# Segment-sum matmuls moved from fp32 to float32r with high and low halves of y, a four-slot row ring, six PSUM banks for the y phase, and a re-laid SBUF arena

A Trainium2 kernel in raw Bass, reviewed for correctness before it was run.

## The reference

~~~python
import numpy as np
import jax
import jax.numpy as jnp
def _softmax(x, axis=-1):
    return jax.nn.softmax(x, axis=axis)
def _gelu(x):
    return jax.nn.gelu(x, approximate=True)
def _silu(x):
    return jax.nn.silu(x)
def _sigmoid(x):
    return jax.nn.sigmoid(x)
def _layernorm(x, axis=-1, eps=1e-05):
    m = jnp.mean(x, axis=axis, keepdims=True)
    v = jnp.var(x, axis=axis, keepdims=True)
    return (x - m) / jnp.sqrt(v + eps)
def _scatter_add(tgt, idx, src, axis=0):
    return tgt.at[idx].add(src)
def _segment_sum(src, seg, n):
    return jax.ops.segment_sum(src, seg, n)
kernel_name = 'mk_gnn_ffn_d1_gnn_r8_7a94a8'
def setup_inputs(seed: int=0):
    np.random.seed(seed)
    _w = jnp.asarray
    def _rec_inputs():
        import jax
        import jax.numpy as jnp
        _gk = jax.random.key(seed)
        x = -0.0003713 + 1 * jax.random.normal(jax.random.fold_in(_gk, 1), (6250, 256), jnp.float32)
        src = jax.random.randint(jax.random.fold_in(_gk, 2), (100000,), 0, 6250, jnp.int32)
        dst = jnp.minimum((6250 * jax.random.uniform(jax.random.fold_in(_gk, 3), (100000,)) ** 2.0).astype(jnp.int32), 49999)
        _o = jnp.argsort(dst, stable=True)
        src = src[_o]
        dst = dst[_o]
        return (x, src, dst)
    x, src, dst = _rec_inputs()
    def _L0_gnn_setup():
        import jax, jax.numpy as jnp
        import numpy as np
        N, E, D_IN, D_OUT = (6250, 200000, 256, 256)
        key = jax.random.key(seed)
        k1, k2, k3, k4, k5, k6 = jax.random.split(key, 6)
        x = jax.random.normal(k1, (N, D_IN), dtype=jnp.float32)
        edge_index = jax.random.randint(k2, (2, E), 0, N, dtype=jnp.int64)
        s = 1.0 / np.sqrt(D_IN)
        W1 = jax.random.uniform(k3, (D_OUT, D_IN), minval=-s, maxval=s, dtype=jnp.float32)
        b1 = jax.random.uniform(k4, (D_OUT,), minval=-s, maxval=s, dtype=jnp.float32)
        W2 = jax.random.uniform(k5, (D_OUT, D_IN), minval=-s, maxval=s, dtype=jnp.float32)
        b2 = jax.random.uniform(k6, (D_OUT,), minval=-s, maxval=s, dtype=jnp.float32)
        return {'x': x, 'W1': W1, 'b1': b1, 'W2': W2, 'b2': b2, 'edge_index': edge_index}
    _L0_gnn_all = _L0_gnn_setup()
    _L0_gnn_in = {k: v for k, v in _L0_gnn_all.items() if k in ('W1', 'b1', 'W2', 'b2')}
    del _L0_gnn_all
    def _L0_ffn_setup():
        import jax, jax.numpy as jnp
        import numpy as np
        B, S, D, H, E, K = (8, 1024, 256, 1024, 8, 2)
        key = jax.random.key(seed)
        ks = jax.random.split(key, 7)
        s_in = 1.0 / np.sqrt(D)
        s_hid = 1.0 / np.sqrt(H)
        return {'x': jax.random.normal(ks[0], (B, S, D), dtype=jnp.float32), 'Wg': jax.random.uniform(ks[1], (E, D), jnp.float32, -s_in, s_in), 'bg': jax.random.uniform(ks[2], (E,), jnp.float32, -s_in, s_in), 'W1': jax.random.uniform(ks[3], (E, H, D), jnp.float32, -s_in, s_in), 'b1': jax.random.uniform(ks[4], (E, H), jnp.float32, -s_in, s_in), 'W2': jax.random.uniform(ks[5], (E, D, H), jnp.float32, -s_hid, s_hid), 'b2': jax.random.uniform(ks[6], (E, D), jnp.float32, -s_hid, s_hid)}
    _L0_ffn_all = _L0_ffn_setup()
    _L0_ffn_in = {k: v for k, v in _L0_ffn_all.items() if k in ('Wg', 'bg', 'W1', 'b1', 'W2', 'b2')}
    del _L0_ffn_all
    return {'x': x, 'src': src, 'dst': dst, 'L0_gnn_W1': _L0_gnn_in['W1'], 'L0_gnn_b1': _L0_gnn_in['b1'], 'L0_gnn_W2': _L0_gnn_in['W2'], 'L0_gnn_b2': _L0_gnn_in['b2'], 'L0_ffn_Wg': _L0_ffn_in['Wg'], 'L0_ffn_bg': _L0_ffn_in['bg'], 'L0_ffn_W1': _L0_ffn_in['W1'], 'L0_ffn_b1': _L0_ffn_in['b1'], 'L0_ffn_W2': _L0_ffn_in['W2'], 'L0_ffn_b2': _L0_ffn_in['b2']}
def reference(x, src, dst, L0_gnn_W1, L0_gnn_b1, L0_gnn_W2, L0_gnn_b2, L0_ffn_Wg, L0_ffn_bg, L0_ffn_W1, L0_ffn_b1, L0_ffn_W2, L0_ffn_b2):
    import jax
    import jax.numpy as jnp
    def _L0_gnn_ref(x, W1, b1, W2, b2, edge_index):
        import jax, jax.numpy as jnp
        import numpy as np
        N, E, D_IN, D_OUT = (6250, 200000, 256, 256)
        dst = edge_index[0]
        nbr = edge_index[1]
        n = x.shape[0]
        agg = jax.ops.segment_sum(x[nbr], dst, num_segments=n)
        cnt = jax.ops.segment_sum(jnp.ones((nbr.shape[0],), x.dtype), dst, num_segments=n)
        mean = agg / jnp.maximum(cnt, 1.0)[:, None]
        return x @ W1.T + b1 + mean @ W2.T + b2
    def _L0_ffn_ref(x, Wg, bg, W1, b1, W2, b2):
        import jax, jax.numpy as jnp
        import numpy as np
        B, S, D, H, E, K = (8, 1024, 256, 1024, 8, 2)
        gate_scores = jnp.einsum('bsd,ed->bse', x, Wg) + bg
        topk_scores, topk_idx = jax.lax.top_k(gate_scores, K)
        topk_probs = jax.nn.softmax(topk_scores, axis=-1)
        combine = jnp.sum(topk_probs[..., None] * jax.nn.one_hot(topk_idx, E, dtype=x.dtype), axis=-2)
        out = jnp.zeros_like(x)
        for e in range(E):
            h = jax.nn.relu(jnp.einsum('bsd,hd->bsh', x, W1[e]) + b1[e])
            y = jnp.einsum('bsh,dh->bsd', h, W2[e]) + b2[e]
            out = out + combine[..., e:e + 1] * y
        return out
    edge_index = jnp.stack([src, dst])
    x = x + _L0_gnn_ref(_layernorm(x, axis=-1), L0_gnn_W1, L0_gnn_b1, L0_gnn_W2, L0_gnn_b2, edge_index)
    x = x + _L0_ffn_ref(_layernorm(x, axis=-1)[None], L0_ffn_Wg, L0_ffn_bg, L0_ffn_W1, L0_ffn_b1, L0_ffn_W2, L0_ffn_b2)[0]
    return x
_drawn_inputs = setup_inputs
def setup_inputs(seed=0):
    import zlib
    import numpy as np
    out = dict(_drawn_inputs(seed))
    spreads = {}
    factors = {'L0_ffn_b1': 6.405, 'L0_ffn_b2': 5.036}
    for name, (base, spread) in spreads.items():
        noise = np.random.default_rng([zlib.crc32(name.encode()), seed]).standard_normal(out[name].shape)
        drawn = base * np.exp(spread * noise) if base else spread * noise
        out[name] = jnp.asarray(drawn.astype(out[name].dtype))
    for name, factor in factors.items():
        out[name] = (out[name] * factor).astype(out[name].dtype)
    return out
~~~

## The kernel before

This version passed the check below.

Parts that the change does not touch are left out, as marked.

~~~python
from contextlib import ExitStack
import concourse.bass as bass
from concourse import mybir
ALU = mybir.AluOpType
ACT = mybir.ActivationFunctionType
AX = mybir.AxisListType
F32 = mybir.dt.float32
F16 = mybir.dt.float16
I32 = mybir.dt.int32
ENG = mybir.EngineType
P = 128
N = 6250
D = 256
DK = D // P
H = 1024
HB = H // P
E = 8
K = 2
EDGES = 100000
NT = -(-N // P)
TAIL = N - (NT - 1) * P
U = 7
NB = NT // U
NP = NT * P
W = D + 1
EPS = 1e-5
EP = 125
EC = EDGES // EP
COLS = [128, 176, 240, 256]
NG = len(COLS)
COL0 = [sum(COLS[:g]) for g in range(NG + 1)]
HALVES = 2
UNIT = HALVES * P
UNITS = [-(-EP * c // UNIT) for c in COLS]
UNIT0 = [sum(UNITS[:g]) for g in range(NG + 1)]
CH = [HALVES * u for u in UNITS]
SEGS = [-(-(u + NT - 1) // 8) * 8 for u in UNITS]
SEG0 = [sum(SEGS[:g]) for g in range(NG + 1)]
RUN = SEGS[0:NG - 1] + [UNITS[NG - 1] + NT - 1]
ALL = SEG0[NG - 1] + RUN[NG - 1]
CHMAX, UMAX, SMAX = max(CH), max(UNITS), max(SEGS)
COUNTS = 1023
assert SEG0[NG] <= COUNTS
RU = 8
BACK = 4
WIDE = 16
BW = NT + 1
TH = WIDE // 2 * BW
RT = [c // WIDE for c in COLS]
RT0 = [sum(RT[:g]) for g in range(NG + 1)]
OH0 = [2 * a for a in RT0]
PC = 8
BY_ACT = 4
FIRST_PLACED = (33, 50)
PT = [c // PC for c in COLS]
PT0 = [sum(PT[:g]) for g in range(NG + 1)]
OHB = 3
QUAD = 4
SEG_BANKS = (0, 1, 2, 3, 6, 7)
NPS = len(SEG_BANKS)
YB = 12
AHEAD = 10
BY_DVE = 4
LAG = 2
FAR = 4
PB = 3
def parts_of(span):
    a, b = 8 * span // 100, 42 * span // 100
    return (0, a), a + LAG + 1, (a + LAG + 2, b), b + LAG + 1, (b + LAG + 2, span - FAR + LAG)
COUNT, START, RANK, WHERE, PLACE = zip(*(parts_of(n - 16) for n in SEGS[0:NG - 1]))
TABLE = [(r[1] + 6, r[1] + 10, r[1] + 14, n - 15, n - 11, n - 7) for r, n in zip(RANK, SEGS)]
SELF = (4, 118)
PAIRS = -(-NT // 2)
STEPS = 2 * PAIRS + 4
# ... lines 75 to 78 left out
FIRST = UNITS[NG - 1] - 3
DRAIN = FIRST + NT + 18
TINY = 1e-30
assert SELF[1] + 4 <= FIRST
UE = U * E
CHUNK = [0, 14, 35, 42, 49]
NCH = len(CHUNK) - 1
LATE = 35
TC = 7
RX = 3
NA = 10
RING3 = SEG0[NG - 1] + FIRST
RANKED = 32
LATE_BESIDE = {0: range(35, 37), 1: range(37, 42), 2: range(42, 47), 3: range(47, 49)}
TAKEN = (3, 8)
def bank_of(n):
    return SEG_BANKS[n % NPS] if n < RING3 else (n - RING3) % 3
def free_after(n):
    return n - NPS + 1 if n < RING3 else max(RING3, n - 3 + 1)
NOWHERE = 1 << 20
T = 128
TT = T // P
def most_blocks(n, buckets, size):
    return (n + buckets * (size - 1)) // size
TILES = most_blocks(K * N, E, T)
SLOTS = (TILES + TILES % 2) * T
SC = SLOTS // P
PAIRED = TILES // 2
COLS_E = K * NT
TX = -(-COLS_E // TC)
FB = CHUNK[1]
COLS_A = K * FB
TA = COLS_A // TC
SB = SC - NA
# ... lines 113 to 115 left out
class Count:
    def __init__(self):
        self.k = 0
    def value(self):
        return self.k
    def up(self):
        self.k += 1
        return self.k
def share(window, total, k):
    a, b = window
    if not a <= k < b:
        return range(0)
    return range(total * (k - a) // (b - a), total * (k - a + 1) // (b - a))
def gnn_moe(nc, x, xt, src, dst, gw1t, gw2t, gb1, gb2, wgt, bg, w1, b1, w2, b2, out):
    ytab = nc.dram_tensor("ytab", [NP, D], F32, kind="Internal").ap()
    xtab = nc.dram_tensor("xtab", [NP + 1, D], F32, kind="Internal").ap()
    ptab = nc.dram_tensor("ptab", [K * NP, 1], F32, kind="Internal").ap()
    xtab_a = nc.dram_tensor("xtab_a", [FB * P + 1, D], F32, kind="Internal").ap()
    ptab_a = nc.dram_tensor("ptab_a", [COLS_A * P, 1], F32, kind="Internal").ap()
    with ExitStack() as ctx:
        def sb(name, shape, dt=F32):
            return ctx.enter_context(nc.sbuf_tensor(name, shape, dt))
        def sem(name):
            return ctx.enter_context(nc.semaphore(name))
        bank = [ctx.enter_context(nc.psum_tensor(f"bank{i}", [P, 512], F32)) for i in range(8)]
# ... lines 141 to 157 left out
        xT = agg[:, 0:NT * D].rearrange("p (i k n) -> p i k n", i=NB, k=DK)
        xn = sb("xn", [P, U, D])
        total, less_mean, square = (sb(n, [P, NT]) for n in ("total", "less_mean", "square"))
        std = sb("std", [P, NT])
        rstd = sb("rstd", [P, NT])
        eps = sb("eps", [P, 1])
        rcnt = sb("rcnt", [P, NT])
        gw = sb("gw", [P, 2, DK, D])
        gb = sb("gb", [P, 2, D])
        gate_w = sb("gate_w", [P, DK, E])
        gate_b = sb("gate_b", [P, E])
        ROOM = 23100
        arena = sb("arena", [P, ROOM])
        room = [0]
        def take(n, dt=F32):
            a = room[0]
            room[0] += n
            assert room[0] <= ROOM
            v = arena[:, a:a + n]
            return v if dt is F32 else v.bitcast(dt)
        def take16(n):
            return take(-(-n // 2), F16)[:, 0:n]
        rows_flat = take(RU * HALVES * W)
        rows = rows_flat.rearrange("p (r h w) -> p r h w", h=HALVES, w=W)
        free_from = room[0]
        val1 = take(EC)
        blk2 = take16(2 * EC).rearrange("p (c r) -> p c r", r=2)
        val1_2 = take16(2 * COLS[0]).rearrange("p (c r) -> p c r", r=2)
        val2_2 = take16(2 * EC).rearrange("p (c r) -> p c r", r=2)
        shared = room[0]
        oh = [take16(2 * TH) for _ in range(OHB)]
        assert max(4 * CHMAX, 2 * TH) <= room[0] - shared
        val_c = arena[:, shared:shared + P * PC].bitcast(F16)
        excl = arena[:, shared:shared + 2 * TH]
        prod0 = take(2 + 2 * TH)
# ... lines 193 to 198 left out
        pos = take(max(COLS))
        pos_cq = take16(4 * max(COLS)).rearrange("p (k c r) -> p k c r", k=2, r=2)
        shared = room[0]
        ohq = [a.rearrange("p (u q) -> p u q", u=PC) for a in (take16(P * PC), take16(P * PC), ohq_c)]
        val = [a.rearrange("p (u v q) -> p u v q", v=2, q=P) for a in (take16(2 * P * PC), take16(2 * P * PC), val_c)]
        ohc = [a.rearrange("p (u c) -> p u c", u=PC) for a in (take16(CHMAX * PC), take16(CHMAX * PC), ohc_c)]
        src_i, dst_i, tmp_i = (arena[:, shared + k * EC:shared + (k + 1) * EC].bitcast(I32) for k in range(3))
        assert shared + 3 * EC <= room[0]
        free_to = room[0]
        onehot16 = [take16(QUAD * HALVES * P).rearrange("p (k m) -> p k m", m=P) for _ in range(2)]
        onehot = [take(QUAD * HALVES * P).rearrange("p (k h m) -> p k h m", h=HALVES, m=P) for _ in range(2)]
        junk = [onehot[k // 8][:, k % 8 // 2, k % 2].bitcast(F16) for k in range(2 * U)]
        rowidx = [take(CHMAX, I32) for _ in range(2)]
        lane2 = [take16(SMAX * HALVES * 2).rearrange("p (k h r) -> p k h r", h=HALVES, r=2) for _ in range(2)]
        offs, slot = ([take(SMAX, I32) for _ in range(2)] for _ in range(2))
        need = [take(SMAX // 2, I32) for _ in range(2)]
        until = [take(UMAX, I32) for _ in range(2)]
        unit, low, high, picked = (take(SMAX) for _ in range(4))
        lane_of = arena[:, room[0]:room[0] + HALVES * SMAX].rearrange("p (k h) -> p k h", h=HALVES)
        unit_i, slot_t = take(SMAX, I32), take(SMAX, I32)
        lane1 = take(CHMAX)
        laneT = take(HALVES * P).rearrange("p (h q) -> p h q", h=HALVES)
        own_b, step_b = take(P), take(P)
        ge_seg, ge_unit = take(SMAX), take(UMAX)
        c3 = [take(3) for _ in range(2)]
        floor_i = take(2, I32)
        floor_f = take(2)
        edge_b = take(2)
        room[0] = 0
        take(4 * D)
        ybuf = take(YB * D).rearrange("p (u d) -> p u d", d=D)
        room[0] = 0
        hT = take(HB * T).rearrange("p (k n) -> p k n", k=HB)
        xgT = take(2 * DK * T).rearrange("p (b k n) -> p b k n", b=2, k=DK)
        ysb = take(2 * TT * D).rearrange("p (b n d) -> p b n d", b=2, n=TT)
        assert room[0] <= free_from
        room[0] = free_from
        XT = 4
        turned = take(XT * D).rearrange("p (r d) -> p r d", d=D)
        turned2 = turned.rearrange("p (b r) d -> p b (r d)", b=2).rearrange("p b (k n) -> p b k n", k=DK)
        junk2 = take16(2 * D).rearrange("p (r d) -> p r d", d=D)
        prodx_ge = take(max(NT * E, TILES * E // 2))
        score, prodx = (a.rearrange("p (t e) -> p t e", e=E) for a in (take(NT * E), prodx_ge[:, 0:NT * E]))
        sel = [take(NT * E).rearrange("p (t e) -> p t e", e=E) for _ in range(2)]
        both_of, incl_of = take(NT * E), take(NT * E)
        fresh_of = take16(NT * E)
        top = take(K * NT).rearrange("p (k t) -> p k t", k=K)
        ex, chosen = take(NT), take(NT)
# ... lines 247 to 285 left out
        FREED = -(-a // W)
        FREED_X = -(-(a + 2 * TT * D) // W)
        G = range(NG)
        s_const, s_tail0, s_clear, s_src, s_dst, s_w, s_w2t = (sem(n) for n in (
            "consts", "tail_zeroed", "sums_cleared", "src_in", "dst_in", "weights_in", "w2t_in"))
        s_x = [sem(f"x_in{i}") for i in range(NB)]
        s_sumx, s_lm, s_lma, s_sqx, s_std, s_rstd = (sem(n) for n in ("summed", "less_mean", "less_mean_by_act", "squared", "std", "rstd"))
        s_w2s, s_w2c = sem("w2_summed"), sem("w2_centred")
        s_mm, s_y = (sem(n) for n in ("linear_done", "y_copied"))
        s_xt = [sem(f"xt_in{i}") for i in range(NB)]
        s_yst = [sem(f"y_stored{b}") for b in range(3)]
        s_ones = sem("row_ones")
        s_v = sem("vector_steps")
        s_oho, s_ohf, s_s0 = (sem(n) for n in (
            "block_onehots", "block_onehots_used", "starts_ready"))
# ... lines 301 to 341 left out
        def out_bank(j, b):
            return bank[7] if isinstance(j, int) and j < NA else bank[5 + b]
        def loaded(eng, table, a, n, top_value):
            _, at = nc.values_load_multi_w_load_instructions(
                table[0:1, a:a + n], engines=[eng], min_val=0, max_val=top_value,
# ... lines 347 to 349 left out
        @block.sync
        def _(sp):
            sp.dma_start(src_i[0:EP, :], src.rearrange("(p c) -> p c", p=EP)).then_inc(s_src, 16)
            sp.dma_start(dst_i[0:EP, :], dst.rearrange("(p c) -> p c", p=EP)).then_inc(s_dst, 16)
            def store_y(j):
                n = min(4, NT - 4 * j)
                sp.wait_ge(s_y, 4 * j + n)
                b = j % 3
                sp.dma_start(y_v[:, 4 * j:4 * j + n, :], ybuf[:, 4 * b:4 * b + n, :]).then_inc(s_yst[b], 16)
            for i in range(NB):
                full = U if i < NB - 1 else U - 1
                sp.dma_start(node[:, i * U:i * U + full, :], x_v[:, i * U:i * U + full, :]).then_inc(s_x[i], 16)
                if i == 0:
                    sp.dma_start(gw[:, 1], gw2t.rearrange("(k p) n -> p k n", p=P)).then_inc(s_w2t, 16)
                if i == NB - 1:
                    sp.wait_ge(s_tail0, 2)
                last = min((i + 1) * U * P, N) - i * U * P
                sp.dma_start(xT[:, i, :, 0:last], xt_cols[:, :, i * U * P:i * U * P + last]).then_inc(s_xt[i], 16)
                if i == NB - 1:
                    sp.dma_start(node[0:TAIL, NT - 1, :], x[(NT - 1) * P:N, :]).then_inc(s_x[NB - 1], 16)
                if i >= NB - 3:
                    store_y(i - NB + 3)
            sp.dma_start(gw[:, 0], gw1t.rearrange("(k p) n -> p k n", p=P)).then_inc(s_w, 16)
            store_y(3)
            sp.dma_start(gb[:, 0], gb1.rearrange("(a n) -> a n", a=1).to_broadcast([P, D])).then_inc(s_w, 16)
# ... lines 375 to 393 left out
            for v in range(UNIT0[NG]):
                sp.wait_ge(s_row[v % RU], 16 * HALVES * (v // RU + 1))
                sp.sem_inc(s_units)
                if v >= BACK:
# ... lines 398 to 404 left out
            def weights(j, b, first):
# ... lines 406 to 412 left out
                sp.dma_start(w1b[:, b].rearrange("p k h -> p (k h)"),
                             w1[bass.ds(e, 1)].rearrange("e p n -> (e p) n"), cond=new).then_inc(s_w1[b], 16)
                sp.dma_start(b1b[:, b], b1[bass.ds(e, 1)].rearrange("e p n -> (e p) n"), cond=new).then_inc(s_w1[b], 16)
                if not first:
                    sp.wait_ge(s_fo, j - 1)
                    sp.sem_inc(s_pass)
                sp.dma_start(w2b[:, b].rearrange("p k d -> p (k d)"),
                             w2[bass.ds(e, 1)].rearrange("e p n -> (e p) n"), cond=new).then_inc(s_w2[b], 16)
                sp.dma_start(b2b[:, b], b2[bass.ds(e, 1), :].to_broadcast([P, D]), cond=new).then_inc(s_w2[b], 16)
            for j in range(NA):
                weights(j, j % 2, j < 2)
# ... lines 424 to 444 left out
        def _(pool):
# ... lines 446 to 448 left out
            pool.memset(node[:, NT - 1, :], 0.0).then_inc(s_tail0, 1)
            pool.memset(xT[:, NB - 1, :, N - (NB - 1) * U * P:U * P], 0.0).then_inc(s_tail0, 1)
            pool.memset(ones[:, :], 1.0).then_inc(s_const, 1)
            pool.memset(ones16[:, :], 1.0).then_inc(s_const, 1)
# ... lines 453 to 475 left out
            def cleared(i):
                at = slice(i * U, (i + 1) * U)
                pool.wait_ge(s_mm, min((i + 1) * U + 1, NT))
                pool.memset(agg3[:, at, 0:D], 0.0).then_inc(s_clear, 1)
                pool.memset(agg3[:, at, D:W], TINY).then_inc(s_clear, 1)
            for i in range(BY_DVE):
                means(i)
            for i in range(NB):
                cleared(i)
            for b in range(3):
                pool.wait_ge(s_yst[b], 16 * (5 if b == 0 else 4))
            pool.memset(rows[:, :, :, D:W], 1.0).then_inc(s_ones, 1)
            for g in G:
                pool.wait_ge(s_rowtab, g + 1)
                for k in range(UNITS[g]):
                    v = UNIT0[g] + k
                    if v >= RU:
                        pool.wait_ge(s_free, v - RU + 1)
                    for h in range(HALVES):
                        c = HALVES * k + h
                        pool.indirect_dma_start(out=rows[:, v % RU, h, 0:D], out_offset=None, in_=ytab[:, :],
                                                in_offset=bass.IndirectOffsetOnAxis(ap=rowidx[g % 2][:, c:c + 1], axis=0)).then_inc(s_row[v % RU], 16)
            for u in range(U):
                pool.wait_ge(s_xa[u], 16 * (FB // U))
            pool.wait_ge(s_h, FREED_X)
            def fetch(j, b, wait):
                pool.wait_ge(s_gst, j + 1)
# ... lines 503 to 506 left out
                for n in range(TT):
                    pool.indirect_dma_start(out=xg[:, b, n, :], out_offset=None, in_=table[:, :],
                                            in_offset=bass.IndirectOffsetOnAxis(ap=gstage[:, b, n:n + 1], axis=0)).then_inc(s_g2[b], 16)
            def fetch_weights(j, b):
                table = ptab_a if isinstance(j, int) and j < NA else ptab
                pool.wait_ge(s_pst, j + 1)
                pool.sem_inc(s_pass)
                for n in range(TT):
                    pool.indirect_dma_start(out=weight[:, b, n:n + 1], out_offset=None, in_=table[:, :],
                                            in_offset=bass.IndirectOffsetOnAxis(ap=pstage[:, b, n:n + 1], axis=0)).then_inc(s_pg[b], 16)
            def deliver(j, b, landed):
                pool.wait_ge(s_sst, j + 1)
# ... lines 519 to 560 left out
        def _(act):
            act.wait_ge(s_const, 5)
            def mean(t):
                if t % U == 0:
                    act.wait_ge(s_x[t // U], 16 if t // U < NB - 1 else 32)
                act.activation(junk[U + t % U], row_of(t), ACT.Copy, scale=-1.0 / D, accum_out=less_mean[:, t:t + 1]).then_inc(s_lma, 1)
            def squares(t):
                if t >= BY_DVE * U:
                    act.wait_ge(s_lma, t + 1 - BY_DVE * U)
                elif t % U == 0:
                    act.wait_ge(s_lm, t // U + 1)
                act.activation(junk[t % U], row_of(t), ACT.Square, bias=less_mean[:, t:t + 1], accum_out=square[:, t:t + 1]).then_inc(s_sqx, 1)
            def roots(i):
                act.wait_ge(s_sqx, (i + 1) * U)
                at = slice(i * U, (i + 1) * U)
                act.activation(std[:, at], square[:, at], ACT.Sqrt, bias=eps[:, 0:1], scale=1.0 / D).then_inc(s_std, 1)
            def keep_y(t):
                act.wait_ge(s_mm, t + 1)
                if t >= YB:
                    act.wait_ge(s_yst[t // 4 % 3], 16 * (t // YB))
                if t % U == 0:
                    act.wait_ge(s_rstd, t // U + 1)
                act.activation(ybuf[:, t % YB, :], bank[t % 4][:, 0:D], ACT.Copy, scale=rstd[:, t:t + 1]).then_inc(s_y, 1)
            def spread(t):
                if BY_DVE * U <= t + 2 < NT:
                    mean(t + 2)
                squares(t)
                if t % U == U - 1:
                    roots(t // U)
            def scaled_column(g, c):
# ... lines 591 to 596 left out
                at = slice(COL0[g] + c, COL0[g] + c + 1)
                act.activation(val[j % PB][0:EP, u, 0, :], ohq[j % PB][0:EP, u, :], ACT.Copy, scale=val1[0:EP, at]).then_inc(s_va, 1)
            for t in range(AHEAD):
                spread(t)
            for t in range(NT + 1):
                if t + AHEAD < NT:
                    spread(t + AHEAD)
                if t < NT:
                    keep_y(t)
                for c in share(FIRST_PLACED, COLS[0], t + 1):
                    if c % PC < BY_ACT:
                        scaled_column(0, c)
            def lanes_widened(q):
                act.wait_ge(s_oh16, q + 1)
                if q >= 2:
                    act.wait_ge(s_agg, QUAD * (q - 1))
                act.activation(onehot[q % 2].rearrange("p k h m -> p (k h) m"), onehot16[q % 2], ACT.Copy).then_inc(s_oh, 1)
            def turned_in(p):
                if p >= 2:
                    act.wait_ge(s_mm1, p - 1)
                first = 2 * p * P
                n = min(2 * P, N - first)
                act.dma_start(turned2[:, p % 2, :, 0:n], xt_cols[:, :, first:first + n]).then_inc(s_xT1[p % 2], 16)
            def moment(t):
                act.wait_ge(s_h, t + 1)
                act.activation(less_mean[:, t:t + 1], total[:, t:t + 1], ACT.Copy, scale=-1.0 / D).then_inc(s_nm2, 1)
            def spread_h(t):
                act.wait_ge(s_nm2, t + 1)
# ... lines 625 to 627 left out
            def roots_h(i):
                act.wait_ge(s_sq2, (i + 1) * U)
                at = slice(i * U, (i + 1) * U)
                act.activation(std[:, at], square[:, at], ACT.Sqrt, bias=eps[:, 0:1], scale=1.0 / D).then_inc(s_std2, 1)
            def turn_h(t):
                act.wait_ge(s_tr2, t + 1)
                if t >= XT:
                    act.wait_ge(s_gate, t - XT + 1)
                act.activation(turned[:, t % XT, :], bank[4 + t % 2][:, 0:D], ACT.Copy).then_inc(s_xT2, 1)
            def normed(t):
                i, u = t // U, t % U
                act.wait_ge(s_rs2, i + 1)
                if i > 0:
                    act.wait_ge(s_xst[u], 16 * i)
                    act.wait_ge(s_xa[u], 16 * min(i, FB // U))
                act.activation(xn[:, u, :], row_of(t), ACT.Identity, bias=less_mean_scaled[:, t:t + 1], scale=rstd[:, t:t + 1]).then_inc(s_xn2, 1)
            def stored(t):
                act.wait_ge(s_xn2, t + 1)
# ... lines 646 to 655 left out
            def tail(r):
# ... lines 657 to 673 left out
                if r == RANKED + 6:
                    act.wait_ge(s_pT, 1)
                    act.activation(prob_rows[0:COLS_A, :], bank[3][0:COLS_A, 0:P], ACT.Copy).then_inc(s_prow, 1)
                if r == RANKED + 7:
                    act.wait_ge(s_prow, 1)
# ... lines 679 to 689 left out
            def token_rows(j):
                act.wait_ge(s_qx, j + 1)
                if j >= RX:
                    act.wait_ge(s_px, j - RX + 1)
                act.activation(ohqv[j % RX][:, 0:TC], ohqx[j % RX][:, 0:TC], ACT.Copy, scale=part[:, 2:3]).then_inc(s_qv, 1)
            def gstaging(j, b, wait):
                if wait:
                    act.wait_ge(s_ft, j - 1)
                act.activation(gstage[:, b], gidx[:, bass.ds(j * TT, TT)], ACT.Copy).then_inc(s_gst, 1)
            def pstaging(j, b, half):
                if half is not None:
                    act.wait_ge(s_pg[b], 16 * TT * half)
                act.activation(pstage[:, b], pidx[:, bass.ds(j * TT, TT)], ACT.Copy).then_inc(s_pst, 1)
            lanes_widened(0)
            for g in G:
                for k in range(RUN[g]):
                    q = (SEG0[g] + k) // QUAD + 1
                    if k % QUAD == 0 and q < SEG0[NG] // QUAD:
                        lanes_widened(q)
                    if g < 3:
# ... lines 710 to 723 left out
            def sstaging(j, b, half):
                if half is not None:
                    act.wait_ge(s_sc2[b], half * 16 * TT)
                act.activation(sstage[:, b], oidx[:, bass.ds(j * TT, TT)], ACT.Copy).then_inc(s_sst, 1)
            tail(51)
            tail(52)
            gstaging(2, 0, True)
            for j in range(NA):
# ... lines 732 to 736 left out
                if j == 4:
                    act.wait_ge(s_pT, 2)
                    act.wait_ge(s_ptab, 16)
                    act.activation(prob_rows[0:COLS_E, :], bank[4][0:COLS_E, 0:P], ACT.Copy).then_inc(s_prow, 1)
                sstaging(j, b, j // 2 if j >= 2 else None)
                if j + 3 < NA:
# ... lines 743 to 772 left out
        def _(pe):
# ... lines 774 to 839 left out
            def lanes_picked(s):
                pe.wait_ge(s_laneT, s + 1)
                for h in range(HALVES):
                    mm = pe.matmul(misc[:, h * SMAX:h * SMAX + SEGS[s]], laneT[0:UNITS[s], h, :], picked[0:UNITS[s], 0:SEGS[s]], start=True, stop=True, skip_group_check=True)
                mm.then_inc(s_e8, 1)
            def y_part(t):
                i, u = divmod(t, U)
                if t == 0:
                    pe.wait_ge(s_w2c, 1)
                if u == 0:
                    pe.wait_ge(s_xt[i], 16)
                if t >= 4:
                    pe.wait_ge(s_y, t - 3)
                for k in range(DK):
                    mm = pe.matmul(bank[t % 4][:, 0:D], xT[:, i, k, u * P:(u + 1) * P], gw[:, 1, k, :],
                                   start=(k == 0), stop=(k == DK - 1))
                mm.then_inc(s_mm, 1)
            pe.wait_ge(s_w2t, 16)
            for k in range(DK):
                mm = pe.matmul(bank[3][:, 0:D], ones[:, :], gw[:, 1, k, :], start=(k == 0), stop=(k == DK - 1))
            mm.then_inc(s_w2s, 1)
            for t in range(RT[0]):
                count_tile(0, t)
            for t in range(NT + 1):
# ... lines 864 to 869 left out
                if t == 36:
                    segment_bounds(0)
                for c in share(FIRST_PLACED, COLS[0], t):
                    place(0, c)
            lanes_turned(0)
            lanes_picked(0)
            pe.wait_ge(s_ones, 1)
            pe.wait_ge(s_y, NT)
            def self_part(t):
                if t % 2 == 0 and t >= 4:
                    p = t // 2 - 2
                    if p == 0:
                        pe.wait_ge(s_w1c, 2)
                    pe.wait_ge(s_xT1[p % 2], 16 * (p // 2 + 1))
# ... lines 884 to 976 left out
            for g in G:
                for k in range(RUN[g]):
                    n = SEG0[g] + k
                    if k == 0:
                        pe.wait_ge(s_tab, g + 1)
                        pe.sem_inc(s_pass)
                    if k % 16 == 0:
                        m = min(16, SEGS[g] - k)
                        at = loaded(ENG.PE, slot[g % 2], k, m, (RU - 1) * HALVES * W)
                        upto = [n_units & COUNTS for n_units in loaded(ENG.PE, need[g % 2], k // 2, m // 2, UNIT0[NG])]
                    if k % QUAD == 0:
                        pe.wait_ge(s_oh, n // QUAD + 1)
                    if k % 2 == 0:
                        pe.wait_ge(s_units, upto[k % 16 // 2])
                    if n >= NPS:
                        pe.wait_ge(s_sum, free_after(n))
                    pair = rows_flat[:, bass.ds(at[k % 16], HALVES * W)]
                    for h in range(HALVES):
                        mm = pe.matmul(bank[bank_of(n)][:, 0:W], onehot[n // QUAD % 2][:, n % QUAD, h, :], pair[:, h * W:(h + 1) * W],
                                       start=(h == 0), stop=(h == HALVES - 1))
                    mm.then_inc(s_agg, 1)
                    if k >= FAR:
                        placed_beside(g, k - FAR)
                    if k >= LAG:
                        beside(g, k - LAG)
                for k in range(RUN[g] - LAG, RUN[g]):
# ... lines 1003 to 1076 left out
        def _(v):
            n_v = Count()
            def step(ins):
                ins.then_inc(s_v, 1)
                v.wait_ge(s_v, n_v.up())
            def begun(ins):
                ins.then_inc(s_v, 1)
                n_v.up()
            def settle():
                v.wait_ge(s_v, n_v.value())
            def pairs(a, u, n):
                return a.rearrange("p (u a) r -> p u a r", a=1).to_broadcast([EP, u, n // 2, 2])
# ... lines 1089 to 1099 left out
            def starts(s):
                v.wait_ge(s_ohf, OH0[s] + RT[s])
                settle()
                for half, b in enumerate((rank_a, rank_b)):
# ... lines 1104 to 1129 left out
            def positions(s):
                C = COLS[s]
# ... lines 1132 to 1172 left out
            def segment_units(s):
# ... lines 1174 to 1178 left out
                begun(v.scalar_tensor_tensor(out=until[b][0:1, 0:UNITS[s]], in0=misc[0:1, SMAX:SMAX + UNITS[s]], scalar=float(SEG0[s]),
                                             in1=iota_c[0:1, 0:UNITS[s]], op0=ALU.add, op1=ALU.add))
                step(v.tensor_tensor(unit[:, 0:n], iota_c[:, 1:n + 1], misc[:, 0:n], ALU.subtract))
                v.sem_inc(s_unit)
                begun(v.tensor_scalar(picked[0:UNITS[s], 0:n], unit[0:UNITS[s], 0:n], float(last), part[0:UNITS[s], 0:1], ALU.min, ALU.is_equal))
                step(v.tensor_scalar(unit_i[0:1, 0:n], unit[0:1, 0:n], float(last), float(UNIT0[s]), ALU.min, ALU.add))
                begun(v.tensor_scalar(need[b][0:1, 0:n // 2], unit_i[0:1, 0:n].rearrange("p (j a) -> p j a", a=2)[:, :, 1], 1, None, ALU.add))
                step(v.tensor_scalar(slot_t[0:1, 0:n], unit_i[0:1, 0:n], RU - 1, None, ALU.bitwise_and))
                begun(v.tensor_scalar(slot[b][0:1, 0:n], slot_t[0:1, 0:n], HALVES * W, None, ALU.mult))
            def segment_bounds(s):
                n = SEGS[s]
                v.wait_ge(s_e3, s + 1)
                begun(v.scalar_tensor_tensor(out=low[:, 0:n], in0=unit[:, 0:n], scalar=-float(UNIT), in1=misc[:, 0:n], op0=ALU.mult, op1=ALU.add))
                step(v.scalar_tensor_tensor(out=high[:, 0:n], in0=unit[:, 0:n], scalar=-float(UNIT), in1=misc[:, SMAX:SMAX + n], op0=ALU.mult, op1=ALU.add))
                v.sem_inc(s_low)
# ... lines 1194 to 1208 left out
            def lanes_kept(s):
                v.wait_ge(s_e6, s + 1)
                v.tensor_copy(laneT[0:UNITS[s]].rearrange("p h q -> p (h q)"), misc[0:UNITS[s], 0:HALVES * P]).then_inc(s_laneT, 1)
            def lanes_of(s):
                n = SEGS[s]
# ... lines 1214 to 1220 left out
                settle()
                for h in range(HALVES):
                    begun(v.scalar_tensor_tensor(out=lane2[s % 2][:, 0:n, h, :], in0=doubled(high[:, 0:n]), scalar=part[:, h:h + 1],
                                                 in1=doubled(at[h]), op0=ALU.is_gt, op1=ALU.mult))
                settle()
                v.sem_inc(s_tab)
            def sums(i):
                v.wait_ge(s_x[i], 16 if i < NB - 1 else 32)
                at = slice(i * U, (i + 1) * U)
                v.tensor_reduce(total[:, at], node[:, at, :], AX.X, ALU.add).then_inc(s_sumx, 1)
            def reciprocals(i):
                v.wait_ge(s_std, i + 1)
                v.reciprocal(rstd[:, i * U:(i + 1) * U], std[:, i * U:(i + 1) * U]).then_inc(s_rstd, 1)
            s_, d_, t_ = src_i[0:EP, :], dst_i[0:EP, :], tmp_i[0:EP, :]
            def twice(a, at):
                return a[:, at].rearrange("p (c r) -> p c r", r=1).to_broadcast([EP, at.stop - at.start, 2])
            first, rest = slice(0, COLS[0]), slice(COLS[0], EC)
# ... lines 1238 to 1245 left out
            v.scalar_tensor_tensor(out=gw[:, 1], in0=bank[3][:, 0:D].rearrange("p (a n) -> p a n", a=1).to_broadcast([P, DK, D]),
                                   scalar=-1.0 / D, in1=gw[:, 1], op0=ALU.mult, op1=ALU.add).then_inc(s_w2c, 1)
            for t in range(3, RT[0]):
                block_onehots(0, t, False)
# ... lines 1250 to 1255 left out
            v.wait_ge(s_dst, 16)
            step(v.tensor_scalar(s_, d_, 7, 7, ALU.bitwise_and, ALU.logical_shift_left))
            step(v.tensor_tensor(val2_2[0:EP], twice(t_, slice(0, EC)), twice(s_, slice(0, EC)), ALU.add))
            sums(3)
            reciprocals(1)
            for t in range(RT[0] + 1):
                rank_slot(0, t)
                if t == 0:
                    step(v.tensor_scalar(t_, d_, 3, None, ALU.logical_shift_right))
                    step(v.tensor_scalar(val1[0:EP, :], t_, 1.0, None, ALU.add))
                    begun(v.tensor_copy(val1_2[0:EP], twice(val1[0:EP, :], first)))
                if t in (2, 4, 7):
                    reciprocals(2 + (2, 4, 7).index(t))
            positions(0)
            segment_steps(0)
            settle()
            reciprocals(5)
            for i in range(PT[0]):
                place_tile(0, i)
                if i == 1:
                    segment_units(0)
                if i == 6:
                    reciprocals(6)
                if i == 5:
                    segment_bounds(0)
            rows_listed(0)
            lanes_kept(0)
            lanes_of(0)
            v.wait_ge(s_w, 16 * 7)
            begun(v.tensor_tensor(gb[:, 0], gb[:, 0], gb[:, 1], ALU.add))
            def lane_onehots(q):
                g = max(g for g in G if SEG0[g] <= q * QUAD)
                k = q * QUAD - SEG0[g]
                if q >= 2:
                    v.wait_ge(s_oh, q - 1)
                m = QUAD * HALVES
                v.tensor_tensor(onehot16[q % 2].rearrange("p k (m r) -> p k m r", r=2),
# ... lines 1293 to 1295 left out
            def centred_weights():
                v.wait_ge(s_w1s, 1)
                v.scalar_tensor_tensor(out=gw[:, 0], in0=bank[5][:, 0:D].rearrange("p (a n) -> p a n", a=1).to_broadcast([P, DK, D]),
                                       scalar=-1.0 / D, in1=gw[:, 0], op0=ALU.mult, op1=ALU.add).then_inc(s_w1c, 1)
                v.scalar_tensor_tensor(out=gate_w[:, :, :], in0=bank[5][:, D:D + E].rearrange("p (a n) -> p a n", a=1).to_broadcast([P, DK, E]),
                                       scalar=-1.0 / D, in1=gate_w[:, :, :], op0=ALU.mult, op1=ALU.add).then_inc(s_w1c, 1)
# ... lines 1302 to 1327 left out
            def spread_out(i):
                at = slice(i * U, (i + 1) * U)
                v.wait_ge(s_std2, i + 1)
                step(v.reciprocal(rstd[:, at], std[:, at]))
                v.tensor_tensor(less_mean_scaled[:, at], less_mean[:, at], rstd[:, at], ALU.mult).then_inc(s_rs2, 1)
            def each_expert(a, n):
                return a.rearrange("p (n a) -> p n a", a=1).to_broadcast([P, n, E])
# ... lines 1335 to 1416 left out
            def first_tiles(n):
                at = slice(0, FB)
                if n == 0:
                    v.tensor_tensor(top[:, 1, at], top[:, 1, at], top[:, 0, at], ALU.subtract).then_inc(s_dif, 1)
                if n == 2:
                    v.wait_ge(s_exp, 1)
# ... lines 1423 to 1510 left out
            for g in G:
                for k in range(RUN[g]):
# ... lines 1513 to 1520 left out
                    a = agg[:, bass.ds(at[k % 16], W)]
                    v.tensor_tensor(a, a, bank[bank_of(n)][:, 0:W], ALU.add).then_inc(s_sum, 1)
                    beside(g, k)
            def totals_read():
# ... lines 1525 to 1615 left out
def kernel(**inputs):
# ... lines 1617 to 1632 left out
    args = [nc.dram_tensor(f"in_{k}", v.shape, mybir.dt.from_np(v.dtype), kind="ExternalInput").ap() for k, v in arrays.items()]
    o = nc.dram_tensor("out_0", (N, D), F32, kind="ExternalOutput").ap()
# ... lines 1635 to 1638 left out
~~~

## The change

The one-hot aggregation matmuls are to run in float32r instead of fp32 without losing fp32 accuracy. ScalarE keeps y rounded to float32r as a high part, and VectorE keeps the remainder as a low part. `ytab` stores both, and each segment accumulates high plus ones and then low in one PSUM group. Rows become twice as wide, so the ring drops to four units. The y phase uses six banks to absorb the extra VectorE step, and the scratch that shared the old row and one-hot space moves elsewhere.

~~~diff
--- before.py
+++ after.py
@@ -5,8 +5,9 @@
 ACT = mybir.ActivationFunctionType
 AX = mybir.AxisListType
 F32 = mybir.dt.float32
 F16 = mybir.dt.float16
+F32R = mybir.dt.float32r
 I32 = mybir.dt.int32
 ENG = mybir.EngineType
 P = 128
 N = 6250
@@ -22,8 +23,9 @@
 U = 7
 NB = NT // U
 NP = NT * P
 W = D + 1
+WP = 2 * D + 2
 EPS = 1e-5
 EP = 125
 EC = EDGES // EP
 COLS = [128, 176, 240, 256]
@@ -40,10 +42,10 @@
 ALL = SEG0[NG - 1] + RUN[NG - 1]
 CHMAX, UMAX, SMAX = max(CH), max(UNITS), max(SEGS)
 COUNTS = 1023
 assert SEG0[NG] <= COUNTS
-RU = 8
-BACK = 4
+RU = 4
+BACK = 1
 WIDE = 16
 BW = NT + 1
 TH = WIDE // 2 * BW
 RT = [c // WIDE for c in COLS]
@@ -58,8 +60,10 @@
 QUAD = 4
 SEG_BANKS = (0, 1, 2, 3, 6, 7)
 NPS = len(SEG_BANKS)
 YB = 12
+Y_BANKS = SEG_BANKS
+NY = len(Y_BANKS)
 AHEAD = 10
 BY_DVE = 4
 LAG = 2
 FAR = 4
@@ -126,9 +130,9 @@
     if not a <= k < b:
         return range(0)
     return range(total * (k - a) // (b - a), total * (k - a + 1) // (b - a))
 def gnn_moe(nc, x, xt, src, dst, gw1t, gw2t, gb1, gb2, wgt, bg, w1, b1, w2, b2, out):
-    ytab = nc.dram_tensor("ytab", [NP, D], F32, kind="Internal").ap()
+    ytab = nc.dram_tensor("ytab", [NP, 2 * D], F32, kind="Internal").ap()
     xtab = nc.dram_tensor("xtab", [NP + 1, D], F32, kind="Internal").ap()
     ptab = nc.dram_tensor("ptab", [K * NP, 1], F32, kind="Internal").ap()
     xtab_a = nc.dram_tensor("xtab_a", [FB * P + 1, D], F32, kind="Internal").ap()
     ptab_a = nc.dram_tensor("ptab_a", [COLS_A * P, 1], F32, kind="Internal").ap()
@@ -165,9 +169,15 @@
         gw = sb("gw", [P, 2, DK, D])
         gb = sb("gb", [P, 2, D])
         gate_w = sb("gate_w", [P, DK, E])
         gate_b = sb("gate_b", [P, E])
-        ROOM = 23100
+        rows_flat = sb("rows", [P, RU * HALVES * WP], F32R)
+        rows = rows_flat[:, :].rearrange("p (r h w) -> p r h w", h=HALVES, w=WP)
+        onehot_flat = sb("onehot", [P, 2 * QUAD * HALVES * P], F32R)
+        onehot = onehot_flat[:, :].rearrange("p (b k h m) -> p b k h m", b=2, h=HALVES, m=P)
+        ybuf = [a[:, 0:4 * 2 * D].rearrange("p (u s d) -> p u s d", s=2, d=D)
+                for a in (rows_flat[:, 0:4 * 2 * D], rows_flat[:, 4 * 2 * D:8 * 2 * D], onehot_flat)]
+        ROOM = 16940
         arena = sb("arena", [P, ROOM])
         room = [0]
         def take(n, dt=F32):
             a = room[0]
@@ -176,10 +186,8 @@
             v = arena[:, a:a + n]
             return v if dt is F32 else v.bitcast(dt)
         def take16(n):
             return take(-(-n // 2), F16)[:, 0:n]
-        rows_flat = take(RU * HALVES * W)
-        rows = rows_flat.rearrange("p (r h w) -> p r h w", h=HALVES, w=W)
         free_from = room[0]
         val1 = take(EC)
         blk2 = take16(2 * EC).rearrange("p (c r) -> p c r", r=2)
         val1_2 = take16(2 * COLS[0]).rearrange("p (c r) -> p c r", r=2)
@@ -205,12 +213,11 @@
         src_i, dst_i, tmp_i = (arena[:, shared + k * EC:shared + (k + 1) * EC].bitcast(I32) for k in range(3))
         assert shared + 3 * EC <= room[0]
         free_to = room[0]
         onehot16 = [take16(QUAD * HALVES * P).rearrange("p (k m) -> p k m", m=P) for _ in range(2)]
-        onehot = [take(QUAD * HALVES * P).rearrange("p (k h m) -> p k h m", h=HALVES, m=P) for _ in range(2)]
-        junk = [onehot[k // 8][:, k % 8 // 2, k % 2].bitcast(F16) for k in range(2 * U)]
         rowidx = [take(CHMAX, I32) for _ in range(2)]
         lane2 = [take16(SMAX * HALVES * 2).rearrange("p (k h r) -> p k h r", h=HALVES, r=2) for _ in range(2)]
+        used_to = room[0]
         offs, slot = ([take(SMAX, I32) for _ in range(2)] for _ in range(2))
         need = [take(SMAX // 2, I32) for _ in range(2)]
         until = [take(UMAX, I32) for _ in range(2)]
         unit, low, high, picked = (take(SMAX) for _ in range(4))
@@ -223,16 +230,16 @@
         c3 = [take(3) for _ in range(2)]
         floor_i = take(2, I32)
         floor_f = take(2)
         edge_b = take(2)
-        room[0] = 0
-        take(4 * D)
-        ybuf = take(YB * D).rearrange("p (u d) -> p u d", d=D)
-        room[0] = 0
+        room[0] = free_to
+        junk = [take16(D) for _ in range(2 * U)]
+        assert room[0] <= used_to
+        room[0] = free_to
         hT = take(HB * T).rearrange("p (k n) -> p k n", k=HB)
         xgT = take(2 * DK * T).rearrange("p (b k n) -> p b k n", b=2, k=DK)
         ysb = take(2 * TT * D).rearrange("p (b n d) -> p b n d", b=2, n=TT)
-        assert room[0] <= free_from
+        assert room[0] <= used_to
         room[0] = free_from
         XT = 4
         turned = take(XT * D).rearrange("p (r d) -> p r d", d=D)
         turned2 = turned.rearrange("p (b r) d -> p b (r d)", b=2).rearrange("p b (k n) -> p b k n", k=DK)
@@ -290,9 +297,9 @@
             "consts", "tail_zeroed", "sums_cleared", "src_in", "dst_in", "weights_in", "w2t_in"))
         s_x = [sem(f"x_in{i}") for i in range(NB)]
         s_sumx, s_lm, s_lma, s_sqx, s_std, s_rstd = (sem(n) for n in ("summed", "less_mean", "less_mean_by_act", "squared", "std", "rstd"))
         s_w2s, s_w2c = sem("w2_summed"), sem("w2_centred")
-        s_mm, s_y = (sem(n) for n in ("linear_done", "y_copied"))
+        s_mm, s_y, s_ylow = (sem(n) for n in ("linear_done", "y_high_kept", "y_low_kept"))
         s_xt = [sem(f"xt_in{i}") for i in range(NB)]
         s_yst = [sem(f"y_stored{b}") for b in range(3)]
         s_ones = sem("row_ones")
         s_v = sem("vector_steps")
@@ -352,11 +359,12 @@
             sp.dma_start(src_i[0:EP, :], src.rearrange("(p c) -> p c", p=EP)).then_inc(s_src, 16)
             sp.dma_start(dst_i[0:EP, :], dst.rearrange("(p c) -> p c", p=EP)).then_inc(s_dst, 16)
             def store_y(j):
                 n = min(4, NT - 4 * j)
-                sp.wait_ge(s_y, 4 * j + n)
+                sp.wait_ge(s_ylow, 4 * j + n)
                 b = j % 3
-                sp.dma_start(y_v[:, 4 * j:4 * j + n, :], ybuf[:, 4 * b:4 * b + n, :]).then_inc(s_yst[b], 16)
+                sp.dma_start(y_v[:, 4 * j:4 * j + n, :],
+                             ybuf[b][:, 0:n].rearrange("p u s d -> p u (s d)").bitcast(F32)).then_inc(s_yst[b], 16)
             for i in range(NB):
                 full = U if i < NB - 1 else U - 1
                 sp.dma_start(node[:, i * U:i * U + full, :], x_v[:, i * U:i * U + full, :]).then_inc(s_x[i], 16)
                 if i == 0:
@@ -483,18 +491,18 @@
             for i in range(NB):
                 cleared(i)
             for b in range(3):
                 pool.wait_ge(s_yst[b], 16 * (5 if b == 0 else 4))
-            pool.memset(rows[:, :, :, D:W], 1.0).then_inc(s_ones, 1)
+            pool.memset(rows[:, :, :, 2 * D:WP].bitcast(F32), 1.0).then_inc(s_ones, 1)
             for g in G:
                 pool.wait_ge(s_rowtab, g + 1)
                 for k in range(UNITS[g]):
                     v = UNIT0[g] + k
                     if v >= RU:
                         pool.wait_ge(s_free, v - RU + 1)
                     for h in range(HALVES):
                         c = HALVES * k + h
-                        pool.indirect_dma_start(out=rows[:, v % RU, h, 0:D], out_offset=None, in_=ytab[:, :],
+                        pool.indirect_dma_start(out=rows[:, v % RU, h, 0:2 * D].bitcast(F32), out_offset=None, in_=ytab[:, :],
                                                 in_offset=bass.IndirectOffsetOnAxis(ap=rowidx[g % 2][:, c:c + 1], axis=0)).then_inc(s_row[v % RU], 16)
             for u in range(U):
                 pool.wait_ge(s_xa[u], 16 * (FB // U))
             pool.wait_ge(s_h, FREED_X)
@@ -579,9 +587,9 @@
                 if t >= YB:
                     act.wait_ge(s_yst[t // 4 % 3], 16 * (t // YB))
                 if t % U == 0:
                     act.wait_ge(s_rstd, t // U + 1)
-                act.activation(ybuf[:, t % YB, :], bank[t % 4][:, 0:D], ACT.Copy, scale=rstd[:, t:t + 1]).then_inc(s_y, 1)
+                act.activation(ybuf[t // 4 % 3][:, t % 4, 1], bank[Y_BANKS[t % NY]][:, 0:D], ACT.Copy, scale=rstd[:, t:t + 1]).then_inc(s_y, 1)
             def spread(t):
                 if BY_DVE * U <= t + 2 < NT:
                     mean(t + 2)
                 squares(t)
@@ -609,9 +617,9 @@
             def lanes_widened(q):
                 act.wait_ge(s_oh16, q + 1)
                 if q >= 2:
                     act.wait_ge(s_agg, QUAD * (q - 1))
-                act.activation(onehot[q % 2].rearrange("p k h m -> p (k h) m"), onehot16[q % 2], ACT.Copy).then_inc(s_oh, 1)
+                act.activation(onehot[:, q % 2].rearrange("p k h m -> p (k h) m"), onehot16[q % 2], ACT.Copy).then_inc(s_oh, 1)
             def turned_in(p):
                 if p >= 2:
                     act.wait_ge(s_mm1, p - 1)
                 first = 2 * p * P
@@ -699,8 +707,9 @@
             def pstaging(j, b, half):
                 if half is not None:
                     act.wait_ge(s_pg[b], 16 * TT * half)
                 act.activation(pstage[:, b], pidx[:, bass.ds(j * TT, TT)], ACT.Copy).then_inc(s_pst, 1)
+            act.wait_ge(s_yst[2], 16 * 4)
             lanes_widened(0)
             for g in G:
                 for k in range(RUN[g]):
                     q = (SEG0[g] + k) // QUAD + 1
@@ -847,12 +856,12 @@
                 if t == 0:
                     pe.wait_ge(s_w2c, 1)
                 if u == 0:
                     pe.wait_ge(s_xt[i], 16)
-                if t >= 4:
-                    pe.wait_ge(s_y, t - 3)
+                if t >= NY:
+                    pe.wait_ge(s_ylow, t - NY + 1)
                 for k in range(DK):
-                    mm = pe.matmul(bank[t % 4][:, 0:D], xT[:, i, k, u * P:(u + 1) * P], gw[:, 1, k, :],
+                    mm = pe.matmul(bank[Y_BANKS[t % NY]][:, 0:D], xT[:, i, k, u * P:(u + 1) * P], gw[:, 1, k, :],
                                    start=(k == 0), stop=(k == DK - 1))
                 mm.then_inc(s_mm, 1)
             pe.wait_ge(s_w2t, 16)
             for k in range(DK):
@@ -873,9 +882,9 @@
                     place(0, c)
             lanes_turned(0)
             lanes_picked(0)
             pe.wait_ge(s_ones, 1)
-            pe.wait_ge(s_y, NT)
+            pe.wait_ge(s_ylow, NT)
             def self_part(t):
                 if t % 2 == 0 and t >= 4:
                     p = t // 2 - 2
                     if p == 0:
@@ -981,20 +990,21 @@
                         pe.wait_ge(s_tab, g + 1)
                         pe.sem_inc(s_pass)
                     if k % 16 == 0:
                         m = min(16, SEGS[g] - k)
-                        at = loaded(ENG.PE, slot[g % 2], k, m, (RU - 1) * HALVES * W)
+                        at = loaded(ENG.PE, slot[g % 2], k, m, (RU - 1) * HALVES * WP)
                         upto = [n_units & COUNTS for n_units in loaded(ENG.PE, need[g % 2], k // 2, m // 2, UNIT0[NG])]
                     if k % QUAD == 0:
                         pe.wait_ge(s_oh, n // QUAD + 1)
                     if k % 2 == 0:
                         pe.wait_ge(s_units, upto[k % 16 // 2])
                     if n >= NPS:
                         pe.wait_ge(s_sum, free_after(n))
-                    pair = rows_flat[:, bass.ds(at[k % 16], HALVES * W)]
+                    pair = rows_flat[:, bass.ds(at[k % 16], HALVES * WP)]
                     for h in range(HALVES):
-                        mm = pe.matmul(bank[bank_of(n)][:, 0:W], onehot[n // QUAD % 2][:, n % QUAD, h, :], pair[:, h * W:(h + 1) * W],
-                                       start=(h == 0), stop=(h == HALVES - 1))
+                        lanes, a = onehot[:, n // QUAD % 2, n % QUAD, h, :], h * WP
+                        pe.matmul(bank[bank_of(n)][:, 0:WP - D], lanes, pair[:, a + D:a + WP], start=(h == 0), stop=False)
+                        mm = pe.matmul(bank[bank_of(n)][:, 0:D], lanes, pair[:, a:a + D], start=False, stop=(h == HALVES - 1))
                     mm.then_inc(s_agg, 1)
                     if k >= FAR:
                         placed_beside(g, k - FAR)
                     if k >= LAG:
@@ -1183,9 +1193,9 @@
                 begun(v.tensor_scalar(picked[0:UNITS[s], 0:n], unit[0:UNITS[s], 0:n], float(last), part[0:UNITS[s], 0:1], ALU.min, ALU.is_equal))
                 step(v.tensor_scalar(unit_i[0:1, 0:n], unit[0:1, 0:n], float(last), float(UNIT0[s]), ALU.min, ALU.add))
                 begun(v.tensor_scalar(need[b][0:1, 0:n // 2], unit_i[0:1, 0:n].rearrange("p (j a) -> p j a", a=2)[:, :, 1], 1, None, ALU.add))
                 step(v.tensor_scalar(slot_t[0:1, 0:n], unit_i[0:1, 0:n], RU - 1, None, ALU.bitwise_and))
-                begun(v.tensor_scalar(slot[b][0:1, 0:n], slot_t[0:1, 0:n], HALVES * W, None, ALU.mult))
+                begun(v.tensor_scalar(slot[b][0:1, 0:n], slot_t[0:1, 0:n], HALVES * WP, None, ALU.mult))
             def segment_bounds(s):
                 n = SEGS[s]
                 v.wait_ge(s_e3, s + 1)
                 begun(v.scalar_tensor_tensor(out=low[:, 0:n], in0=unit[:, 0:n], scalar=-float(UNIT), in1=misc[:, 0:n], op0=ALU.mult, op1=ALU.add))
@@ -1227,8 +1237,17 @@
             def sums(i):
                 v.wait_ge(s_x[i], 16 if i < NB - 1 else 32)
                 at = slice(i * U, (i + 1) * U)
                 v.tensor_reduce(total[:, at], node[:, at, :], AX.X, ALU.add).then_inc(s_sumx, 1)
+            low_kept = Count()
+            def keep_y_low(t):
+                v.wait_ge(s_y, t + 1)
+                v.scalar_tensor_tensor(out=ybuf[t // 4 % 3][:, t % 4, 0], in0=bank[Y_BANKS[t % NY]][:, 0:D], scalar=rstd[:, t:t + 1],
+                                       in1=ybuf[t // 4 % 3][:, t % 4, 1].bitcast(F32), op0=ALU.mult, op1=ALU.subtract).then_inc(s_ylow, 1)
+            def keep_y_low_to(t):
+                while low_kept.value() < min(t, NT):
+                    keep_y_low(low_kept.value())
+                    low_kept.up()
             def reciprocals(i):
                 v.wait_ge(s_std, i + 1)
                 v.reciprocal(rstd[:, i * U:(i + 1) * U], std[:, i * U:(i + 1) * U]).then_inc(s_rstd, 1)
             s_, d_, t_ = src_i[0:EP, :], dst_i[0:EP, :], tmp_i[0:EP, :]
@@ -1258,8 +1277,9 @@
             step(v.tensor_tensor(val2_2[0:EP], twice(t_, slice(0, EC)), twice(s_, slice(0, EC)), ALU.add))
             sums(3)
             reciprocals(1)
             for t in range(RT[0] + 1):
+                keep_y_low_to(7 - NY + 2 - (-24 * t // (RT[0] + 1)))
                 rank_slot(0, t)
                 if t == 0:
                     step(v.tensor_scalar(t_, d_, 3, None, ALU.logical_shift_right))
                     step(v.tensor_scalar(val1[0:EP, :], t_, 1.0, None, ALU.add))
@@ -1270,15 +1290,17 @@
             segment_steps(0)
             settle()
             reciprocals(5)
             for i in range(PT[0]):
+                keep_y_low_to(FIRST_PLACED[0] - 4 + i)
                 place_tile(0, i)
                 if i == 1:
                     segment_units(0)
                 if i == 6:
                     reciprocals(6)
                 if i == 5:
                     segment_bounds(0)
+            keep_y_low_to(NT)
             rows_listed(0)
             lanes_kept(0)
             lanes_of(0)
             v.wait_ge(s_w, 16 * 7)
~~~

## The check

The check is the build for the chip, then a run in the instruction-level simulator with its race detector on. The run must end, and the outputs must be finite and agree with the reference within bounds. The ways it can end:

A. it passes
B. a data race: two accesses to the same memory (SBUF, PSUM or DRAM) that nothing orders, a PSUM bank conflict among them
C. a semaphore race: a wait that different increments can meet, or an increment or clear that is not ordered with a wait and can change what the wait sees
D. deadlock or hang: instructions wait on each other for ever, whether the build finds the cycle, the simulator stops, or the run times out
E. NaN or inf turns up in an output or on the way
F. wrong values: finite, but they differ from the reference by more than the check allows
G. a read of memory that was never written or still holds another tile's data, or an access out of bounds
H. the build refuses the kernel: no space, an operand or instruction that the hardware rules do not allow, or a check of the builder such as low-precision accumulation
I. the chip stops the program with an error

## The review, before the run

**Row layout and sums.** A gathered row is low `[0:D]`, high `[D:2D]`, then ones `[2D:WP]`. The first matmul puts high and ones into columns 0:258, and the second adds low into 0:256. Only h=0 of the first has `start=True`. VectorE reads `0:W`, so column 256 is the count. All widths and offsets are even. The one-hots are exact, and low is `bank*rstd - high`, so the pair keeps nearly fp32 precision.

**y banks.** PE writes `Y_BANKS[t % 6]` after `s_ylow >= t-5`. ACT reads after `s_mm`, and VectorE reads after `s_y`. The `s_ylow` wait therefore covers both readers. The w2 sum in bank 3 is closed by `s_w2c`. Banks 6 and 7 are already segment banks while `misc` and the rank banks serve later groups, so those names should lie in 4 and 5.

**ybuf.** The three buffers alias the two halves of `rows` and `onehot`.
- The 13 stores split 5/4/4, matching the Pool waits and `act.wait_ge(s_yst[2], 16 * 4)`.
- Slot reuse is ordered by `s_yst` to ACT, then by `s_y` to VectorE.
- SP waits on `s_ylow`, which implies both halves are written.
- `rstd`, written and read on VectorE, is ordered through `s_rstd`, ACT and `s_y`.

**Arena.** 23100 − 4112 − 2048 = 16940. `used_to - free_to` = 1024 + 500 + 704 = 2228, which holds junk (1792) and hT/xgT/ysb (2048).
- Junk ends before `rows_listed(0)`, because `reciprocals(6)` waits on `roots(6)`, which waits for every square.
- hT, xgT and ysb shared the live rows before, so their writes should already follow PE's last segment. That point also follows the reads of `onehot16`, `lane2` and `rowidx`, through `s_oh16`, `s_oh`, `s_row` and `s_units`.

**Deadlock in the y phase.** VectorE is now in PE's loop, so its program order matters.
- In the rank loop the kept counts are 3, 6, 9, 11, 14, 17, 19, 22, 25. With 25 kept, PE may run `y_part(30)`. The formula suggests a PE rank window of 7 to 31, whose last trip is 30. This fits exactly, with no slack, and those PE lines are not shown.
- In the place loop 29+i are kept. Tile i reuses a buffer after PE trip 32+ceil(1.0625(i−2)). At i=15 that needs 41 kept against 44.
- `segment_bounds(0)` at PE trip 36 needs 31, and VectorE has 34 at i=5.
- Reciprocals: tile 21 needs `reciprocals(3)`, done at t=4. Tile 35 needs number 5, done before placing. Tile 42 needs number 6, done at i=6.
- SP's `store_y(0)` holds back x load 5 until four lows exist, at t=1. ACT first needs that load at trip 23.

**Row ring.** With `BACK=1`, SP announces unit v before waiting for unit v−1 to finish. PE's pair wait reaches at most one unit ahead. `until = SEG0 + u + blocks begun` is exactly the segments through unit u, so the wait is reachable. `BACK` stays below `RU`, so a slot is freed before its reuse. `s_row` cannot mix two trips: unit v+4 is gathered only after SP has waited for unit v. Slot 3 ends at 3084 + 1028 = 4112.

**Build.** All engine-written y and one-hot operands carry the float32r dtype. The DMA path and the ones memset go through `.bitcast(F32)`, which avoids a DMA cast and keeps the bits. A verifier demanding a float32r writer for every matmul operand would object to these. A group check by column could also dislike `stop` on 256 of 258 columns. Hardware ignores `last_mm`, as the Trainium skill's "PSUM — Partial Sum Buffer" states.

**Least trust.** The exact fit of `keep_y_low_to(7 - NY + 2 - ...)` with the hidden PE trips comes first, then the float32r producer rule.

A 0.57, B 0.07, C 0.02, D 0.11, E 0.02, F 0.05, G 0.03, H 0.12, I 0.01

Forecast: A

## The result

The version passed the check. It also gave the right result on a Trainium2 chip.

## Which parts matter

Each of these was run through the same check:

- the change without its part at lines 851 to 996 (from `if t >= 4:`) of the kernel before: was refused by the build ("AssertionError: matmul contraction dimension (K) mismatch: lhsT has 2, rhs has 128 /   line 1656, in kernel: gnn_moe(nc, *args, o) /   line 781, in gnn_moe: @block.tensor")

## Why

The accesses and counts that can be followed in the printed lines all close. The riskiest place is the new loop in which PE, ScalarE and VectorE wait on one another during the y phase.

**Y-phase order.** VectorE's order is the rank loop, then `positions(0)`, `segment_steps(0)`, `reciprocals(5)`, then the place loop.
- `reciprocals(5)` waits for `roots(5)`, which ScalarE issues in `spread(41)`. That is trip 31 of its loop, after `keep_y(30)`.
- `keep_y(30)` needs `y_part(30)`, and that waits for `s_ylow` to reach 30 − 6 + 1 = 25.
- The last rank trip, t = 8, calls `keep_y_low_to(7 - NY + 2 - (-24 * t // (RT[0] + 1)))`, which is 7 − 6 + 2 + 22 = 25.

The margin is zero. One tile fewer would leave PE before `y_part(30)`, ScalarE before `keep_y(30)` and VectorE no further than `reciprocals(5)`, with the next `keep_y_low_to` placed after that wait: a deadlock (not run). In the place loop 29 + i tiles are kept, and the needs counted there have slack.

**y banks.** Each bank now has two readers. `pe.wait_ge(s_ylow, t - NY + 1)` covers both, because VectorE reads only after `s_y`. Leaving the wait on `s_y` would let PE overwrite a bank that VectorE still reads (not run). `pe.wait_ge(s_ylow, NT)` does the same for the first segments.

**Memory shared with `ybuf`.** The 13 stores split 5, 4 and 4 over the three semaphores. Pool waits for all of them before the ones memset and the gathers. ScalarE now has `act.wait_ge(s_yst[2], 16 * 4)`, because `onehot` holds the third buffer. `s_oh16` orders VectorE's writes there but not the last store's read, so without the new wait that read would race (not run). `junk` had to leave `onehot` for the same reason: ScalarE runs ten tiles ahead and would write over y rows not yet stored.

**PSUM groups.** `start` is set only on the first matmul with h = 0, over columns 0:258. The low matmul then finds its bits set and adds. On the chip a `start` on it too would clear the bits, and high would be overwritten: finite wrong sums (not run). VectorE reads `0:W`, so column 257 is never used.

**Ring.** Slot offsets reach 3 · 1028 = 3084, and 3084 + 1028 = 4112 is the row buffer's length. The mask `RU - 1` works because 4 is a power of two. `BACK` falls with `RU`. If the lines after `if v >= BACK:` are what raise `s_free`, then `BACK = 4` with `RU = 4` would make SP wait for unit 4 while Pool waits for SP to free unit 0 (not run).

**Numerics.** High is the float32r copy, and low is `bank*rstd - high` with high read through `.bitcast(F32)`. The one-hots and ones are exact, so the split itself should lose no more than the remainder's rounding.

**The run with a part left out.** Without the PE part, the old index `onehot[n // QUAD % 2][:, n % QUAD, h, :]` meets a view whose first axis is now the partition. It picks one partition and leaves the axis b of size 2 in front, hence "lhsT has 2, rhs has 128". That shows the view and its user must change together. It says nothing about the waits, since the build stopped first.

The evidence does not settle which of the new waits are needed in practice, or how the hidden PE, rank and SP lines count. It also does not show how much accuracy the low half contributes.

## On a chip

The version also gave the right result on a Trainium2 chip, so nothing is left open about whether it can run there. That result does not show every timing: the Trainium skill's "PSUM — Partial Sum Buffer" says that two engines in one bank and quadrant at once raise an error or return wrong data, and here, within one y bank, the semaphore order in the code is what keeps PE, ScalarE and VectorE apart. How float32r rounds on the chip compared with the simulator is not shown beyond the outputs agreeing within bounds.

## The review in hindsight

The forecast was right. What decided it was treating VectorE as a new member of PE's loop and counting `s_ylow` against program order, together with the store count of 5, 4 and 4 over the aliased buffers.

One step was weaker than it needed to be: "The formula suggests a PE rank window of 7 to 31, whose last trip is 30. This fits exactly, with no slack, and those PE lines are not shown." That rests the zero margin on a guessed window. The printed code already fixes the same number: `reciprocals(5)` waits on `roots(5)` in ScalarE's trip 31, behind `keep_y(30)`, which needs 25 lows.

The line "Tile 35 needs number 5, done before placing" checked only who needs the reciprocal. It did not check what `reciprocals(5)` itself waits for. Counting that would have closed the tightest visible wait and justified less than 0.11 on D for the shown part. The hidden PE trips would still have remained open.

The doubt about a float32r producer rule was reasonable from the text alone; the build accepted the bitcasts.

## What to carry to other kernels

When a second engine becomes a reader of a PSUM bank or the writer of half a buffer, check that every release wait covers all the readers and every consumer's wait covers all the writers (the last one's semaphore does so if that engine is itself ordered after the others), and recount each buffer that shares the memory. When that engine has a long program of its own, list each blocking wait in its order and compute how far the other engines must get before it returns; the margin may be exactly zero. In a PSUM accumulation group split over several matmuls, check that only the first in each bank and quadrant carries `start`. If a tensor's view gains or moves an axis, change its users with it, as the refused build with the old index shows.
